# A change to a kernel

A Trainium2 kernel in raw Bass. Each change is traced through the code before it is run; then its result is given, and at the end why.

## The inputs

The reference program's inputs, by name, type and shape:

~~~text
x: float32 [64, 128, 256]
ctx_1024: float32 [64, 128, 256]
L0_xattn_Wq: float32 [256, 16]
L0_xattn_bq: float32 [16]
L0_xattn_Wout: float32 [256, 256]
L0_xattn_bout: float32 [256]
L0_ffn_w_gate: float32 [704, 256]
L0_ffn_w_up: float32 [704, 256]
L0_ffn_w_down: float32 [256, 704]
~~~

## The kernel

This version passes the check below. Parts that the changes do not touch are left out, as marked.

~~~python
import math
from contextlib import ExitStack
import concourse.bass as bass
from concourse import mybir
ALU = mybir.AluOpType
ACT = mybir.ActivationFunctionType
AX = mybir.AxisListType
F32 = mybir.dt.float32
F16 = mybir.dt.float16
BF16 = mybir.dt.bfloat16
U16 = mybir.dt.uint16
U32 = mybir.dt.uint32
P = 128
B, L, D = 64, 128, 256
DH = 16
HEADS = D // DH
FF = 704
K_TOP = 12
BLK = 16
NBX = D // BLK
# ... lines 21 to 23 left out
KC = D // P
# ... lines 25 to 30 left out
TINY = 1e-12
EXP16, ONE16 = 0x7F80, 0x3F80
HALF16 = 0x0040
MAGIC16 = 6 * 128
STICKY = 1.0 + 2.0 ** -9
ANCHOR_FLOOR = 1.6 * 512.0
ANCHOR_BIAS = math.sqrt(ANCHOR_FLOOR)
ANCHOR_SLOPE = math.sqrt(math.sqrt(1024.0) - ANCHOR_BIAS) / 1.95
TINY_FLOOR = 2.0 ** -100
X_SCALE = 2.0 ** 11
QT = 4
# ... lines 42 to 47 stand in the diff
N_GU = len(SEGS) - 2
W_FIRST = 2
NP = B // 2
IH = BLK // 2
RUN_H, RUN_X = 2 * NBH, 2 * NBX
K_H, K_HQ, K_XQ, K_W, K_R = 3, 3, 4, 4, 3
NS = 2 * (NBH + NBX)
SC0 = -2
DA = D + 1
FIRST, END = -4, NP + 4
A_BANK = (4, 6, 0, 1)
PICK_BANK = (2, 3, 5, 7)
N_PIECES = 4
def need(eng, sem, count):
    if not isinstance(count, int) or count > 0:
        eng.wait_ge(sem, count)
def high_half(ap):
    return ap.bitcast(U16).rearrange("p (n two) -> p n two", two=2)[:, :, 1]
def build(nc, x, ctx, wq, bq, wout, bout, w_gate, w_up, w_down, out):
    es = ExitStack()
    with es:
        def sb(name, shape, dt=F32):
            return es.enter_context(nc.sbuf_tensor(name, shape, dt))
        def sem(name):
            return es.enter_context(nc.semaphore(name))
        g_dram = nc.dram_tensor("g_scratch", [P, 2 * P], F32, kind="Internal").ap()
        w_dram = nc.dram_tensor("w_scratch", [P, 2 * P], F32, kind="Internal").ap()
        a_dram = nc.dram_tensor("a_scratch", [B * ROWS8, DA], F32, kind="Internal").ap()
        xs = sb("xs", [P, B, D])
        ident = sb("ident", [P, P])
        ident16 = sb("ident16", [P, P], F16)
        ones = sb("ones", [P, P])
# ... lines 80 to 86 stand in the diff
        guT = [sb(f"guT_{part}", [P, KC, 2 * FF], F16) for part in ("hi", "lo")]
        dT_hi = sb("dT_hi", [P, DCH, D], F16)
        dT_lo = sb("dT_lo", [P, LOCH, D], F16)
        w_raw = sb("w_raw", [P, WCOLS])
        w_bm = sb("w_bm", [P, WCOLS // BLK])
        w_rs = sb("w_rs", [P, WCOLS // BLK])
        w_s = sb("w_s", [P, WCOLS // BLK])
        w_q = [sb(f"w_q_{part}", [P, WCOLS], F16) for part in ("hi", "lo")]
        w_max = sb("w_max", [P, 2])
        w_pow = sb("w_pow", [P, 2])
        w_inv = sb("w_inv", [P, 2])
        w_fac = sb("w_fac", [P, 2])
        inv_gu = sb("inv_gu", [P, 1])
        inv_out = sb("inv_out", [P, 1])
        h_in = sb("h_in", [P, 1])
        out_fac = sb("out_fac", [P, 1])
        tiny = sb("tiny", [P, NS])
        root = sb("root", [P, 1])
        h_tmp = sb("h_tmp", [P, 2])
        ctx_sb = sb("ctx_sb", [P, AHEAD, QT, D])
        a_bst = sb("a_bst", [P, 2, QT, 6])
# ... lines 108 to 118 stand in the diff
        dg = sb("dg", [P, P])
        corr = sb("corr", [P, 3, P + 4])
        top = sb("top", [P, 2, 8])
        nmx = sb("nmx", [P, 1])
        tsum = sb("tsum", [P, 2])
        wexp = sb("wexp", [P, P])
        w2 = sb("w2", [P, P])
        cT = sb("cT", [P, P])
        wp = sb("wp", [P, 2, DA])
        a_sb = sb("a_sb", [P, 4, DA])
        m_sum = sb("m_sum", [P, 3])
        neg_mean = sb("neg_mean", [P, B])
        s_nm = sb("s_nm", [P, 2, 2])
        s_sq = sb("s_sq", [P, 2, 2])
        s_ve = sb("s_ve", [P, 2, 2])
        s_r = sb("s_r", [P, 2, 2])
        s_nmr = sb("s_nmr", [P, 2, 2])
        bm = sb("bm", [P, 3, NS])
        sh = sb("sh", [P, 2, 2 * NS], BF16)
        sl = sb("sl", [P, 2, 2 * NS], F16)
        hb = sb("hb", [P, 2 * FF])
        y_h = sb("y_h", [P, 2 * FF])
        h_t = sb("h_t", [P, 2 * FF], U16)
# ... lines 142 to 147 stand in the diff
        y_x = w_raw[:, 2 * FF + 4 * DA + 2 * D:2 * FF + 4 * DA + 4 * D]
        a_xTf = a_xT[:, :, :, :].rearrange("p a c n -> p (a c n)")
        pick = w_raw[:, 0:4 * P].rearrange("p (j l) -> p j l", j=4)
        of = a_xTf[:, 4 * D:8 * D].rearrange("p (a n) -> p a n", a=4)
        sq_out = w_raw[:, 2 * FF + 4 * DA + 4 * D:2 * FF + 4 * DA + 6 * D].rearrange("p (t n) -> p t n", t=2)
        h_g = w_q[1][:, 0:2 * FF].bitcast(U16)
        z_y = w_raw[:, 2 * FF:4 * FF]
        z_c = w_q[1][:, 2 * FF:4 * FF].bitcast(U16)
        z_t = w_q[1][:, 4 * FF:6 * FF].bitcast(U16)
        ctx16 = ctx_sb[:, :, :, :].rearrange("p a t d -> p (a t d)").bitcast(F16)
        hq = ctx16[:, 0:8 * FF].rearrange("p (a t n) -> p a t n", a=2, t=2)
        xq = ctx16[:, 8 * FF:8 * FF + 8 * D].rearrange("p (a t w n) -> p a t w n", a=2, t=2, w=2)
        d_prod = ctx16[:, 4 * FF:8 * FF].bitcast(F32)
        hqT = sb("hqT", [P, 4, DCH, P], F16)
        xqT = a_xTf[:, 0:4 * D].bitcast(F16).rearrange("p (a c n) -> p a c n", a=2, n=P)
        a_cT = hqT[:, :, :, :].rearrange("p a c n -> p (a c n)").bitcast(F32)[:, 0:4 * QT * P].rearrange(
            "p (a c n) -> p a c n", a=2, n=P)
        ps = es.enter_context(nc.psum_tensor("ps", [P, 8, 512], F32))
        def bank(k):
            return ps[:, k, :]
        def bank16(k):
            return ps[:, k, :].bitcast(F16).rearrange("p (c n) -> p c n", n=P)
        s = {n: sem(n) for n in (
# ... lines 171 to 177 stand in the diff
            "hT0", "hT1", "hT2", "hT3", "xT0", "xT1", "gate_done", "gu_done", "sil_done", "d_done")}
        x_loaded = [s["x_loaded0"], s["x_loaded1"], s["x_loaded2"], s["x_loaded3"]]
        c_loaded = [s["c_loaded0"], s["c_loaded1"], s["c_loaded2"], s["c_loaded3"]]
        stored = [s["stored0"], s["stored1"], s["stored2"], s["stored3"]]
        a_io = [s["a_io0"], s["a_io1"], s["a_io2"], s["a_io3"]]
        hT = [s["hT0"], s["hT1"], s["hT2"], s["hT3"]]
        xT = [s["xT0"], s["xT1"]]
        attn_loaded = [s["attn_loaded0"], s["attn_loaded1"]]
        def gu_out(i):
            p = i % 2
# ... lines 188 to 223 left out
        for part in range(2):
            for kc in range(KC):
# ... lines 226 to 231 left out
        EARLY, GU_FILLS = 4, 2 * 2 * KC
        def evacuate_weights(eng, fills):
            for f in fills:
                kind, part, a, b = FILLS[f]
                eng.wait_ge(s["w_tr"], f + 1)
                src = bank16(f % 4 if f < GU_FILLS else 6 + f % 2)
                if kind == "gu":
                    last = eng.activation(guT[part][:, a, b * FF:(b + 1) * FF].rearrange("p (ih c il) -> p c ih il", ih=IH, il=2),
                                          src.rearrange("p c n -> p (c n)")[:, b * (FF % P):b * (FF % P) + FF].rearrange(
                                              "p (c ih il) -> p c ih il", ih=IH, il=2), ACT.Copy)
                else:
                    flat = src.rearrange("p c n -> p (c n)")
                    whole = b - 1 if part == 1 and a + b == LOCH else b
                    dst = (dT_hi if part == 0 else dT_lo)[:, a:a + b, :].rearrange("p c n -> p (c n)")
                    if whole < b:
                        eng.activation(dst[0:HALF, whole * D:b * D], flat[0:HALF, whole * D:b * D], ACT.Copy)
                    last = eng.activation(dst[:, 0:whole * D], flat[:, 0:whole * D], ACT.Copy)
                last.then_inc(s["w_ev"], 1)
        block = es.enter_context(nc.Block())
        @block.sync
        def _(sp):
            def load_x(i):
                if i >= AHEAD:
                    sp.wait_ge(s["stats"], 2 * (i - AHEAD + 1))
                sp.dma_start(xs[:, QT * i:QT * (i + 1), :], x[QT * i:QT * (i + 1)].rearrange("b l d -> l b d")
                             ).then_inc(x_loaded[i % AHEAD], 16)
            def load_c(i):
                if i >= AHEAD:
                    sp.wait_ge(s["trc"], 2 * (i - AHEAD + 1))
                sp.dma_start(ctx_sb[:, i % AHEAD], ctx[QT * i:QT * (i + 1)].rearrange("b l d -> l b d")
                             ).then_inc(c_loaded[i % AHEAD], 16)
            load_x(0)
# ... lines 264 to 272 stand in the diff
                c0, r0 = m * (whole + 1), m * half
                sp.dma_start(w_raw[:, c0 * D:(c0 + whole) * D].rearrange("p (c n) -> p c n", n=D),
                             w[r0:r0 + whole * P].rearrange("(c p) n -> p c n", p=P)).then_inc(s["w_loaded"], 16)
                sp.dma_start(w_raw[m * half:m * half + half, whole * D:(whole + 1) * D], w[(1 - m) * whole * P:(1 - m) * whole * P + half]
                             ).then_inc(s["w_loaded"], 16)
            for i in range(2, NQ):
                if i == NQ - 2:
                    down_v = w_raw[:, 256 * GU_CH:WCOLS].rearrange("p (c n) -> p c n", n=FF)
                    sp.dma_start(down_v, w_down.rearrange("(c p) n -> p c n", p=P)).then_inc(s["d_loaded"], 16)
                load_x(i)
                load_c(i)
            sp.dma_start(bout_bc[:, 0:D], bout.rearrange("(a n) -> a n", a=1).broadcast_to([P, D])
                         ).then_inc(s["late_loaded"], 16)
            sp.dma_start(wout_sb[:, :, 0:D], wout.rearrange("(c p) n -> p c n", p=P)).then_inc(s["late_loaded"], 16)
            sp.wait_ge(s["g_ev"], 1)
            sp.dma_start(g_dram.rearrange("p (a n) -> p a n", a=2), g2[:, :].unsqueeze(1).broadcast_to([P, 2, P])).then_inc(s["g_io"], 16)
            sp.wait_ge(s["g_io"], 16)
            sp.dma_start(dg[:, :], bass.AP(g_dram.tensor, 0, [[2 * P + 1, P], [1, P]])).then_inc(s["g_io"], 16)
            sp.wait_ge(s["t_steps"], 7)
            sp.dma_start(w_dram.rearrange("p (a n) -> p a n", a=2), w2[:, :].unsqueeze(1).broadcast_to([P, 2, P])).then_inc(s["t_io"], 16)
            sp.wait_ge(s["t_io"], 16)
            sp.dma_start(cT[:, :], bass.AP(w_dram.tensor, P, [[2 * P - 1, P], [1, P]])).then_inc(s["t_io"], 16)
            def load_attn(n):
                if n >= 4:
                    sp.wait_ge(s["x1_done"], n - 1)
                if n == 2 or n % (NP // 4) == 0:
                    sp.wait_ge(a_io[n // (NP // 4)], 16)
                for t in range(2):
                    row = (2 * n + t) * ROWS8 * DA
                    sp.dma_start(attn[:, n % 2, t, :], bass.AP(a_dram.tensor, row, [[0, HEADS], [DA, ROWS8], [1, DA]])
                                 ).then_inc(attn_loaded[n % 2], 16)
            def turn_h(i):
                if i // 2 == NP - 1:
                    sp.wait_ge(s["z_done"], i % 2 + 1)
                else:
                    if i // 2 >= NP - 3:
                        sp.wait_ge(s["z_lo"], i // 2 - NP + 4)
                    else:
                        sp.wait_ge(s["loh"], i + 1)
                    sp.wait_ge(s["h4_steps"], K_HQ * (i // 2 + 1))
                need(sp, s["d_done"], i - 3)
                sp.dma_start_transpose(hqT[:, i % 4, :, :], hq[:, (i // 2) % 2, i % 2, :]).then_inc(hT[i % 4], 16)
            def turn_x(n):
                sp.wait_ge(s["x4_steps"], K_XQ * (n + 1))
                need(sp, s["gu_done"], 2 * (n - 1))
                sp.dma_start_transpose(xqT[:, n % 2, :, :], xq[:, n % 2].rearrange("p t w n -> p (t w n)")).then_inc(xT[n % 2], 16)
            def store(i):
                sp.wait_ge(s["o_done"], i + 1)
                sp.dma_start(out[i], of[:, i % 4, :]).then_inc(stored[i % 4], 16)
            def store_attn(g):
                sp.wait_ge(s["t_steps"], 12 + g)
                sp.dma_start(a_dram[P * g:P * (g + 1), :], a_sb[:, g, :]).then_inc(a_io[g], 16)
# ... lines 325 to 346 left out
            for p in range(4):
                sp.wait_ge(stored[p], 4 * B)
        @block.gpsimd
        def _(pool):
            pool.memset(wq_sb[:], 0.0).then_inc(s["consts"], 1)
            pool.memset(bq_col[:], 0.0).then_inc(s["consts"], 1)
            pool.memset(ident[:], 0.0).then_inc(s["consts"], 1)
            pool.memset(ones[:], 1.0).then_inc(s["consts"], 1)
# ... lines 355 to 359 left out
            pool.affine_select(out=ident[:], in_=ident[:], compare_op=ALU.not_equal, fill=1.0, base=0,
                               pattern=[[-1, P]], channel_multiplier=1).then_inc(s["consts"], 1)
            pool.wait_ge(s["consts"], 6)
            pool.tensor_copy(ident16[:], ident[:]).then_inc(s["consts"], 1)
            def w_lo(g):
                pool.wait_ge(s["w_hi"], g + 1)
                if g + 1 < N_GU:
                    pool.wait_ge(s["w_steps"], finish_at(g + 1) + 3)
                pool.tensor_tensor(chunks_of(w_q[1], g), runs_of(g), chunks_of(w_q[0], g), ALU.subtract
                                   ).then_inc(s["w_lo"], 1)
# ... lines 370 to 381 stand in the diff
                if i + 2 < NQ:
                    rstd_a(i + 2)
                if turn(i - 3) is not None:
                    w_lo(turn(i - 3))
            pool.wait_ge(s["w_split"], 3 * N_GU)
            pool.memset(pick[:, :, :], 0.0).then_inc(s["pick_set"], 1)
            pool.wait_ge(s["pick_set"], 1)
            pool.affine_select(out=pick.rearrange("p j (h r) -> p j h r", r=ROWS8), in_=pick.rearrange("p j (h r) -> p j h r", r=ROWS8),
                               compare_op=ALU.not_equal, fill=1.0, base=0, pattern=[[-ROWS8, 4], [0, HEADS], [-1, ROWS8]],
                               channel_multiplier=1).then_inc(s["pick_set"], 1)
            w_lo(N_GU)
            w_lo(N_GU + 1)
            def last_low_scales(t):
# ... lines 395 to 398 left out
                pool.tensor_tensor(sl[:, 0, cols].rearrange(two, two=2),
                                   bm[:, 1, t * NBH:(t + 1) * NBH].unsqueeze(2).broadcast_to([P, NBH, 2]),
                                   sh[:, 0, cols].rearrange(two, two=2), ALU.subtract).then_inc(s["z_sl"], 1)
            def low_h(j):
# ... lines 403 to 406 left out
                for t in range(2):
                    pool.tensor_tensor(
                        hq[:, j % 2, t, FF:2 * FF].rearrange("p (ih r) -> p ih r", ih=IH),
                        h_g.bitcast(F16).rearrange("p (ih t r) -> p t ih r", ih=IH, t=2)[:, t],
                        sl[:, (j + 1) % 2, t * RUN_H:(t + 1) * RUN_H].unsqueeze(1).broadcast_to([P, IH, RUN_H]),
                        ALU.mult).then_inc(s["loh"], 1)
            def low_scales(st):
                if scaled(st):
# ... lines 415 to 422 left out
                    pool.tensor_tensor(sl[:, st % 2, 2 * n0:2 * n1].rearrange(two, two=2),
                                       bm[:, 1, n0:n1].unsqueeze(2).broadcast_to([P, n1 - n0, 2]),
                                       sh[:, st % 2, 2 * n0:2 * n1].rearrange(two, two=2), ALU.subtract).then_inc(s["sl"], 1)
            for st in range(FIRST, END):
# ... lines 427 to 439 left out
                if pair_ok(n):
                    pool.wait_ge(s["sq_done"], n + 1)
                    need(pool, s["xn_ready"], n - 1)
                    pool.tensor_scalar(s_ve[:, n % 2], s_sq[:, n % 2], 1.0 / D, LN_EPS, ALU.mult, ALU.add).then_inc(s["pool_st"], 1)
# ... lines 444 to 446 left out
                    pool.tensor_tensor(s_nmr[:, n % 2], s_nm[:, n % 2], s_r[:, n % 2], ALU.mult).then_inc(s["pool_st"], 1)
# ... lines 448 to 450 left out
                if pair_ok(n) and n >= 2:
# ... lines 452 to 457 left out
                    pool.tensor_tensor(x1, x1, attn[:, n % 2, :, 0:D], ALU.add)
                    pool.tensor_tensor(s_nm[:, n % 2], neg_mean[:, 2 * n:2 * n + 2], attn[:, n % 2, :, D], ALU.add
                                       ).then_inc(s["x1_done"], 1)
        @block.scalar
        def _(act):
            def w_hi(g):
                act.wait_ge(s["w_steps"], finish_at(g) + 3)
                act.activation(chunks_of(w_q[0], g), runs_of(g), ACT.Copy).then_inc(s["w_hi"], 1)
            def split(t, c, y, done, at, unit):
                top = high_half(y).bitcast(BF16)
                act.activation(c.bitcast(BF16), top, ACT.Square, scale=ANCHOR_SLOPE * unit).then_inc(done, 1)
                act.activation(t.bitcast(F16), top, ACT.Copy, scale=STICKY * unit).then_inc(done, 1)
# ... lines 470 to 475 left out
                    act.wait_ge(s["root_set"], 1)
                split(scratch(h_t, g), scratch(h_c, g), scratch(y_h, g), s["w_split"], 3 * g, 1.0)
            def evac_x(i, u):
                act.wait_ge(s["trx"], 2 * i + u + 1)
                need(act, s["proj"], i - 1)
                act.activation(a_xT[:, i % 2, QT * u:QT * (u + 1), :].rearrange("p c n -> p (c n)"), bank(u), ACT.Copy
                               ).then_inc(s["evx"], 1)
            def evac_c(i, u):
                act.wait_ge(s["trc"], 2 * i + u + 1)
                need(act, s["proj"], i - 1)
# ... lines 486 to 512 stand in the diff
            w_hi(N_GU)
            w_hi(N_GU + 1)
            act.preload_act_table(ACT.Silu)
            def silu(i):
                act.wait_ge(s["gate_done"], i + 1)
                act.activation(sil[:, i % 2, :], gu_out(i)[:, 0:FF], ACT.Silu, scale=inv_gu[:, 0:1]).then_inc(s["sil_done"], 1)
            def residual(i):
                act.wait_ge(s["d_done"], i + 1)
                need(act, stored[i % 4], 16 * (i // 4))
                act.activation(of[:, i % 4, :], bank(6 + i % 2)[:, 0:D], ACT.Copy, scale=inv_out[:, 0:1]).then_inc(s["o_done"], 1)
            def last_split(t):
# ... lines 524 to 526 left out
                act.activation(sh[:, 0, cols].rearrange(two, two=2),
                               bm[:, 1, t * NBH:(t + 1) * NBH].unsqueeze(2).broadcast_to([P, NBH, 2]), ACT.Copy).then_inc(s["z_sh"], 1)
# ... lines 529 to 532 left out
                act.activation(tt.bitcast(F16), top, ACT.Copy, scale=STICKY * X_SCALE).then_inc(s["z_split"], 1)
                act.wait_ge(s["z_split"], 3 * t + 1)
                act.activation(c.bitcast(BF16), c.bitcast(BF16), ACT.Square, bias=root[:, 0:1]).then_inc(s["z_split"], 1)
            def normalise_x(e):
                if pair_ok(e):
                    act.wait_ge(s["pool_st"], K_R * (e + 1))
                    need(act, s["yx_done"], e - 1)
                    for t in range(2):
                        last = act.activation(xn[:, e % 2, t * D:(t + 1) * D], xs[:, 2 * e + t, :], ACT.Identity,
                                              scale=s_r[:, e % 2, t:t + 1], bias=s_nmr[:, e % 2, t:t + 1])
                    last.then_inc(s["xn_ready"], 1)
            def square_x(b):
                if pair_ok(b):
# ... lines 546 to 548 left out
                    for t in range(2):
                        last = act.activation(sq_out[:, t, :], xs[:, 2 * b + t, :], ACT.Square, bias=s_nm[:, b % 2, t:t + 1],
                                              accum_out=s_sq[:, b % 2, t:t + 1])
                    last.then_inc(s["sq_done"], 1)
            def scale_high(st):
                if scaled(st):
# ... lines 555 to 559 left out
                    act.activation(sh[:, st % 2, 2 * n0:2 * n1].rearrange("p (b two) -> p b two", two=2),
                                   bm[:, 1, n0:n1].unsqueeze(2).broadcast_to([P, n1 - n0, 2]), ACT.Copy
# ... lines 562 to 616 left out
        def _(pe):
            pe.wait_ge(s["consts"], 7)
            def turn_c(i, u):
                if u == 0:
                    pe.wait_ge(c_loaded[i % AHEAD], 16 * (i // AHEAD + 1))
                need(pe, s["evc"], 2 * (i - 1) + u + 1)
                for t in range(2):
                    for c in range(KC):
                        last = pe.transpose(bank(2 + u)[:, (2 * t + c) * P:(2 * t + c + 1) * P],
                                            ctx_sb[:, i % AHEAD, 2 * u + t, c * P:(c + 1) * P], ident[:, :])
                last.then_inc(s["trc"], 1)
            def turn_x(i, u):
                if u == 0:
                    pe.wait_ge(x_loaded[i % AHEAD], 16 * (i // AHEAD + 1))
                need(pe, s["evx"], 2 * (i - 1) + u + 1)
                for t in range(2):
                    for c in range(KC):
                        last = pe.transpose(bank(u)[:, (2 * t + c) * P:(2 * t + c + 1) * P],
# ... lines 635 to 676 stand in the diff
                if i == W_FIRST:
# ... lines 678 to 689 stand in the diff
            def transpose_weights(f):
                kind, part, a, b = FILLS[f]
                need(pe, s["w_ev"], f - 3 if f < GU_FILLS else f - 1)
                dst = bank16(f % 4 if f < GU_FILLS else 6 + f % 2)
                if kind == "gu":
                    chunks = range(0, FF // P + 1) if b == 0 else range(FF // P, GU_CH)
                    for k, c in enumerate(chunks):
                        last = pe.transpose(dst[:, k, :], w_q[part][:, 256 * c + P * a:256 * c + P * (a + 1)], ident16[:, :])
                else:
                    for k in range(b):
                        for dc in range(2):
# ... lines 701 to 705 left out
                                pieces = [(0, c * P - FF, P)]
                            elif c == LOCH - 1:
                                pieces = [(0, FF - HALF, HALF)]
                            else:
                                pieces = [(0, c * P, P)]
                            for at, col, m in pieces:
                                last = pe.transpose(dst[at:at + m, 2 * k + dc, :],
                                                    w_q[part][:, o + col:o + col + m], ident16[:, :])
                last.then_inc(s["w_tr"], 1)
            for f in range(EARLY):
# ... lines 716 to 725 stand in the diff
            pe.wait_ge(s["late_loaded"], 32)
# ... lines 727 to 733 stand in the diff
                for h in range(2):
                    if g == 0:
                        pe.wait_ge(s["t_steps"], 10 + h)
                    last = pe.matmul(bank(A_BANK[g])[:, 0:DA], v_rows[:, P * g:P * (g + 1), h], wp[:, h, :],
                                     start=(h == 0), stop=(h == 1))
                last.then_inc(s["t_pe"], 1)
                if g == 1:
                    pe.wait_ge(s["t_steps"], 12)
                    pe.wait_ge(s["pick_set"], 2)
                    for j in range(4):
                        pe.matmul(bank(PICK_BANK[j])[:, 0:DA], pick[:, j, :], a_sb[:, 0, :], start=True, stop=True).then_inc(s["picked"], 1)
            def gu_bank(i, k):
                n0, n1 = 512 * k, min(512 * (k + 1), 2 * FF)
                dst = gu_out(i)[:, n0:n1]
                xt = xqT[:, (i // 2) % 2, 4 * (i % 2):4 * (i % 2) + 4, :]
                for c in range(KC):
                    pe.matmul(dst, xt[:, c, :], guT[0][:, c, n0:n1], start=(c == 0), stop=False)
                    pe.matmul(dst, xt[:, c, :], guT[1][:, c, n0:n1], start=False, stop=False)
                    last = pe.matmul(dst, xt[:, KC + c, :], guT[0][:, c, n0:n1], start=False, stop=(c == KC - 1))
                return last
            def down(j):
                dst = bank(6 + j % 2)[:, 0:D]
                pe.wait_ge(hT[j % 4], 16 * (j // 4 + 1))
                need(pe, s["o_done"], j - 1)
                for c in range(DCH):
                    pe.matmul(dst, hqT[:, j % 4, c, :], dT_hi[:, c, :], start=(c == 0), stop=False)
                    if c < LOCH:
                        pe.matmul(dst, hqT[:, j % 4, c, :], dT_lo[:, c, :], start=False, stop=False)
                pe.matmul(dst, ident_out[:, :], xs[:, j, :], start=False, stop=True).then_inc(s["d_done"], 1)
# ... lines 763 to 769 left out
            for _ in range(28):
                pe.matmul(bank(4)[:, 0:P], ones[:, :], ident[:, :], start=True, stop=True)
# ... lines 772 to 792 left out
        def _(dve):
# ... lines 794 to 800 left out
            def w_segment(g):
# ... lines 802 to 808 left out
                dve.tensor_tensor(y.rearrange(runs, ih=IH, il=2),
                                  w_raw[:, o:o + n].rearrange("p (b ih il) -> p ih b il", ih=IH, il=2),
                                  w_rs[:, b0:b0 + nb].unsqueeze(1).unsqueeze(3).broadcast_to(shape), ALU.mult).then_inc(ws, 1)
                if g in (0, N_GU):
                    cols, part = cols_of(g)
                    dve.wait_ge(ws, at + 1)
                    dve.tensor_scalar(w_s[:, cols], w_s[:, cols], w_fac[:, part:part + 1], DOWN, ALU.mult, ALU.mult)
            def w_finish(g):
# ... lines 817 to 829 left out
                dve.tensor_tensor(product(g).rearrange(runs, ih=IH, il=2),
                                  c.bitcast(F16).rearrange(runs, ih=IH, il=2),
                                  w_s[:, b0:b0 + nb].unsqueeze(1).unsqueeze(3).broadcast_to(shape), ALU.mult).then_inc(ws, 1)
            def stats_a(i):
                dve.wait_ge(x_loaded[i % AHEAD], 16 * (i // AHEAD + 1))
                need(dve, s["pool_a"], 2 * (i - 1))
                for t in range(QT):
                    last = dve.bn_stats(a_bst[:, i % 2, t, :], xs[:, QT * i + t, :])
                last.then_inc(s["stats"], 1)
                dve.wait_ge(s["stats"], 2 * i + 1)
# ... lines 840 to 854 stand in the diff
                dve.wait_ge(s["d_loaded"] if part else s["w_loaded"], 16 if part else 16 * N_PIECES)
                dve.tensor_reduce(w_bm[:, cols], w_raw[:, BLK * cols.start:BLK * cols.stop].rearrange("p (b i) -> p b i", i=BLK),
                                  AX.X, ALU.max, apply_absolute_value=True).then_inc(ws, 1)
                dve.wait_ge(ws, at + 1)
                dve.tensor_reduce(w_max[:, part:part + 1], w_bm[:, cols], AX.X, ALU.max).then_inc(ws, 1)
                dve.tensor_scalar(w_s[:, cols], w_bm[:, cols], SIXTH, TINY, ALU.mult, ALU.max).then_inc(ws, 1)
                dve.wait_ge(ws, at + 3)
                dve.reciprocal(w_rs[:, cols], w_s[:, cols]).then_inc(ws, 1)
            def w_largest(part, src):
                dve.wait_ge(s["w_spread"], part + 1)
                dve.tensor_reduce(w_pow[:, part:part + 1], src, AX.X, ALU.max).then_inc(s["w_pool"], 1)
            def w_scales(part):
                one = slice(part, part + 1)
                at = part * (seg_at(N_GU - 1) + K_W)
                dve.wait_ge(s["w_pool"], part + 1)
                dve.tensor_scalar(w_pow[:, one].bitcast(U32), w_pow[:, one].bitcast(U32), 0x7F800000, None, ALU.bitwise_and
                                  ).then_inc(ws, 1)
                dve.wait_ge(ws, at + 5)
                dve.tensor_scalar(w_inv[:, one], w_pow[:, one], 2.0 ** -50, 2.0 ** -13, ALU.max, ALU.mult).then_inc(ws, 1)
                dve.wait_ge(ws, at + 6)
                dve.reciprocal(w_fac[:, one], w_inv[:, one]).then_inc(ws, 1)
            dve.memset(root[:, :], ANCHOR_BIAS).then_inc(s["root_set"], 1)
            stats_a(0)
# ... lines 878 to 884 stand in the diff
                last = dve.tensor_copy(qT[:, k, P:P + 1], bq_col[:, :])
            last.then_inc(s["q_bias"], 1)
            w_prepare(0)
            for i in range(NQ):
                if i + 2 < NQ:
# ... lines 890 to 897 stand in the diff
                    w_finish(turn(i - 1))
                if turn(i) is not None:
# ... lines 900 to 906 stand in the diff
            w_segment(N_GU + 1)
            cs = s["c_steps"]
            dve.tensor_scalar(inv_gu[:, :], w_inv[:, 0:1], DOWN / X_SCALE, None, ALU.mult)
            dve.tensor_scalar(h_tmp[:, 0:1], w_fac[:, 0:1], w_fac[:, 0:1], 2.0 ** (-5 - 26), ALU.mult, ALU.mult).then_inc(cs, 1)
            dve.tensor_scalar(h_tmp[:, 1:2], w_inv[:, 0:1], w_inv[:, 0:1], 2.0 ** (5 + 26), ALU.mult, ALU.mult).then_inc(cs, 1)
            dve.wait_ge(cs, 2)
            dve.memset(tiny[:, :], TINY * X_SCALE)
            dve.tensor_scalar(h_in[:, 0:1], h_tmp[:, 0:1], inv_gu[:, 0:1], DOWN / X_SCALE, ALU.mult, ALU.mult).then_inc(cs, 1)
            dve.wait_ge(cs, 3)
            dve.tensor_scalar(tiny[:, 0:RUN_H], tiny[:, 0:RUN_H], h_tmp[:, 0:1], 1.0 / X_SCALE, ALU.mult, ALU.mult).then_inc(cs, 1)
# ... lines 917 to 919 left out
            dve.tensor_reduce(m_sum[:, 0:2], wout_sb[:, :, 0:D], AX.X, ALU.add)
            dve.tensor_reduce(m_sum[:, 2:3], bout_bc[:, 0:D], AX.X, ALU.add).then_inc(s["m_sums"], 1)
            dve.wait_ge(s["m_sums"], 1)
            dve.tensor_scalar(wout_sb[:, :, D], m_sum[:, 0:2], -1.0 / D, None, ALU.mult)
            dve.tensor_scalar(bout_bc[:, D:DA], m_sum[:, 2:3], -1.0 / D, None, ALU.mult).then_inc(s["m_sums"], 1)
# ... lines 925 to 927 left out
            dve.tensor_scalar(corr[:, 0, 0:P], bank(4)[:, 0:P], 1.0 / (B * DH), None, ALU.mult).then_inc(ts, 1)
# ... lines 929 to 932 left out
            dve.tensor_scalar(nmx[:, :], top[:, 0, 0:1], -1.0, None, ALU.mult).then_inc(ts, 1)
# ... lines 934 to 940 left out
            dve.scalar_tensor_tensor(out=w2[:, :], in0=corr[:, 2, 0:P], scalar=-big, in1=wexp[:, :],
                                     op0=ALU.is_equal, op1=ALU.mult).then_inc(ts, 1)
            dve.wait_ge(ts, 7)
            dve.tensor_reduce(tsum[:, 0:1], w2[:, :], AX.X, ALU.add).then_inc(ts, 1)
            dve.wait_ge(ts, 8)
            dve.reciprocal(tsum[:, 1:2], tsum[:, 0:1]).then_inc(ts, 1)
            dve.wait_ge(s["trc"], 2 * NQ)
            w_finish(N_GU)
            w_finish(N_GU + 1)
            for h in range(2):
                dve.wait_ge(s["t_pe"], 2 + h)
                dve.wait_ge(ts, 9)
                dve.tensor_scalar(wp[:, h, :], bank(5 + 2 * h)[:, 0:DA], tsum[:, 1:2], None, ALU.mult).then_inc(ts, 1)
            for g in range(4):
                dve.wait_ge(s["t_pe"], 4 + g)
                dve.tensor_tensor(a_sb[:, g, :], bank(A_BANK[g])[:, 0:DA], bout_bc[:, :], ALU.add).then_inc(ts, 1)
                if g < 2:
# ... lines 958 to 961 left out
                    dve.tensor_tensor(x1, x1, part[:, :, 0:D], ALU.add)
                    dve.tensor_tensor(s_nm[:, g, :], neg_mean[:, 2 * g:2 * g + 2], part[:, :, D], ALU.add).then_inc(s["x1_done"], 1)
            dve.tensor_scalar(inv_out[:, :], w_inv[:, 1:2], h_tmp[:, 1:2], None, ALU.mult).then_inc(cs, 1)
# ... lines 965 to 967 left out
            dve.wait_ge(s["trx"], 2 * NQ)
            dve.tensor_scalar(ident_out[:, :], ident[:, :], out_fac[:, 0:1], None, ALU.mult).then_inc(s["id_out"], 1)
            hs, sc, h4, x4 = s["h_steps"], s["sc_steps"], s["h4_steps"], s["x4_steps"]
            runs = "p (ih b il) -> p ih b il"
            def gate_up(i):
# ... lines 973 to 978 left out
                dve.scalar_tensor_tensor(out=h_v, in0=gu_out(i)[:, FF:2 * FF].rearrange(split, ih=IH), scalar=h_in[:, 0:1],
                                         in1=sil[:, i % 2, :].rearrange(split, ih=IH), op0=ALU.mult, op1=ALU.mult
                                         ).then_inc(hs, 1)
            def times_runs(dst, q, scale, n):
                return dve.tensor_tensor(dst.rearrange("p t (ih r) -> p ih t r", ih=IH),
                                         q.bitcast(F16).rearrange("p (ih t r) -> p ih t r", ih=IH, t=2),
                                         scale.rearrange("p (t r) -> p t r", t=2).unsqueeze(1).broadcast_to([P, IH, 2, n]), ALU.mult)
            def last_scale(t):
# ... lines 987 to 993 left out
                dve.scalar_tensor_tensor(out=bm[:, 1, cols], in0=bm[:, 0, cols], scalar=SIXTH * X_SCALE, in1=tiny[:, cols],
                                         op0=ALU.mult, op1=ALU.max).then_inc(s["z_scale"], 1)
                dve.wait_ge(s["z_scale"], 2 * t + 1)
                dve.reciprocal(bm[:, 2, cols], bm[:, 1, cols]).then_inc(s["z_scale"], 1)
            def last_y(t):
                dve.wait_ge(s["z_scale"], 2 * t + 2)
                dve.tensor_tensor(tile_of(z_y, t).rearrange("p ih (b il) -> p ih b il", il=2),
                                  tile_of(hb[:, :], t).rearrange("p ih (b il) -> p ih b il", il=2),
                                  bm[:, 2, t * NBH:(t + 1) * NBH].unsqueeze(1).unsqueeze(3).broadcast_to([P, IH, NBH, 2]), ALU.mult
                                  ).then_inc(s["z_y"], 1)
            def last_grid(t):
# ... lines 1005 to 1011 left out
                dst = hq[:, (NP - 1) % 2, t]
                for part, scale in ((0, sh), (1, sl)):
                    if part:
                        dve.wait_ge(s["z_sl"], t + 1)
                    last = dve.tensor_tensor(dst[:, part * FF:(part + 1) * FF].rearrange("p (ih r) -> p ih r", ih=IH), c.bitcast(F16),
                                             scale[:, 0, t * RUN_H:(t + 1) * RUN_H].unsqueeze(1).broadcast_to([P, IH, RUN_H]), ALU.mult)
                last.then_inc(s["z_done"], 1)
# ... lines 1019 to 1047 left out
            def scaling_x(xb):
                need(dve, s["x_split"], 3 * xb)
                dve.tensor_tensor(y_x.rearrange(runs, ih=IH, il=2),
                                  xn[:, xb % 2, :].rearrange("p (b ih il) -> p ih b il", ih=IH, il=2),
                                  bm[:, 2, RUN_H:NS].unsqueeze(1).unsqueeze(3).broadcast_to([P, IH, 2 * NBX, 2]), ALU.mult
                                  ).then_inc(s["yx_done"], 1)
            def scaling_h(j):
                need(dve, s["h_split"], 3 * j)
                dve.tensor_tensor(y_h[:, :].rearrange(runs, ih=IH, il=2), hb[:, :].rearrange(runs, ih=IH, il=2),
                                  bm[:, 2, 0:RUN_H].unsqueeze(1).unsqueeze(3).broadcast_to([P, IH, 2 * NBH, 2]), ALU.mult
# ... lines 1058 to 1062 left out
            def scales(st):
                if scaled(st):
# ... lines 1065 to 1070 left out
                    dve.scalar_tensor_tensor(out=bm[:, 1, n0:n1], in0=bm[:, 0, n0:n1], scalar=SIXTH * X_SCALE, in1=tiny[:, n0:n1],
                                             op0=ALU.mult, op1=ALU.max).then_inc(sc, 1)
# ... lines 1073 to 1136 left out
def kernel(**inputs):
# ... lines 1138 to 1147 left out
    args.append(nc.dram_tensor("out_0_dram", (B, L, D), _mybir.dt.float32, kind="ExternalOutput").ap())
# ... lines 1149 to 1151 left out
~~~

## The check

Each version is built for the chip and then run in the instruction-level simulator with its race detector on. The run must end, and the outputs must be finite and agree with the reference within bounds. A version can fail by a data race, a semaphore race, a deadlock, NaN or inf, wrong values, a read of memory that it has not written, or a refusal by the build. The simulator fills memory that was never written with NaN and refuses most reads of bytes that still belong to an earlier tile. The race detector takes semaphore waits and drains, with what follows from them, as order. Queue order serves between TensorE's matmuls and transposes, except in the row-tile case below; on another engine it does not order a compute instruction's write after an earlier compute instruction's read, whatever the distance. It also counts as data races, when nothing orders them, two engines on one PSUM bank and 32-partition quadrant, reads included; two matmuls from different row tiles of one tiling mode into one bank and quadrant; and two Pool instructions in which different Q7 cores both read or both write the same 16 partitions, the cores being counted from each operand's start partition. A wait on an engine's compute instruction covers its earlier compute instructions. Most reads of SBUF or PSUM bytes last written under another tensor's name are refused, padding included.

## Change 1, to the kernel above

~~~diff
--- before.py
+++ after.py
@@ -42,6 +42,8 @@
 NQ = B // QT
 AHEAD = 4
 SLOT = P // QT
+NO = NQ // 2
+PAD = SLOT + DH
 GU_CH = 2 * FF // P
 SEGS = [(256 * c, 256 * min(2, GU_CH - c)) for c in range(0, GU_CH, 2)] + [(256 * GU_CH + FF * j, FF) for j in range(2)]
 WCOLS = 256 * GU_CH + 2 * FF
@@ -80,7 +82,7 @@
         eps_sb = sb("eps_sb", [P, QT])
         neg_one = sb("neg_one", [P, QT])
         neg_half = sb("neg_half", [P, QT])
-        wq_sb = sb("wq_sb", [P, KC, SLOT])
+        wq_sb = sb("wq_sb", [P, KC, PAD])
         bq_col = sb("bq_col", [P, 1])
         bout_bc = sb("bout_bc", [P, DA])
         wout_sb = sb("wout_sb", [P, 2, DA])
@@ -108,11 +110,11 @@
         a_mv = sb("a_mv", [P, 2, QT, 2])
         a_ve = sb("a_ve", [P, 2, QT])
         a_r = sb("a_r", [P, 2, QT])
+        a_rb = sb("a_rb", [P, 2, QT, 2, DH])
         ident_out = sb("ident_out", [P, P])
-        wq_x = sb("wq_x", [P, KC, SLOT])
+        wq_x = sb("wq_x", [P, KC, PAD])
         a_xT = sb("a_xT", [P, 2, 2 * QT, P])
         qT = sb("qT", [P, 2, P + 1])
-        kT = sb("kT", [P, 2, P])
         v_all = sb("v_all", [P, B * DH])
         g2 = sb("g2", [P, P])
         g_bias = sb("g_bias", [P, 1])
@@ -142,6 +144,7 @@
         h_c = sb("h_c", [P, 2 * FF], U16)
         x_t = sb("x_t", [P, 2 * D], U16)
         x_c = sb("x_c", [P, 2 * D], U16)
+        kT = a_sb[:, :, :].rearrange("p g n -> p (g n)")[:, 0:NO * P].rearrange("p (o n) -> p o n", n=P)
         sil = w_raw[:, 0:2 * FF].rearrange("p (a n) -> p a n", a=2)
         attn = w_raw[:, 2 * FF:2 * FF + 4 * DA].rearrange("p (a t n) -> p a t n", a=2, t=2)
         xn = w_q[0][:, :].bitcast(F32)[:, 0:4 * D].rearrange("p (a n) -> p a n", a=2)
@@ -171,7 +174,7 @@
             "w_loaded", "d_loaded", "c_steps", "small_loaded", "late_loaded", "x_loaded0", "x_loaded1", "x_loaded2", "x_loaded3",
             "c_loaded0", "c_loaded1", "c_loaded2", "c_loaded3", "attn_loaded0", "attn_loaded1",
             "stored0", "stored1", "stored2", "stored3", "consts", "w_steps", "w_pool", "w_spread", "w_lo", "w_hi", "w_split", "root_set", "w_tr", "w_ev",
-            "stats", "pool_a", "wq_sum", "r_ev", "wq_mid", "trx", "trc", "evx", "evc", "proj", "qk_ev", "v_tr", "v_ev",
+            "stats", "pool_a", "r_wide", "wq_sum", "r_ev", "wq_mid", "trx", "trc", "evx", "evc", "proj", "octet", "k_ev", "qk_ev", "v_tr", "v_ev",
             "q_bias", "g_done", "g_col", "g_ev", "g_io", "t_steps", "t_pe", "t_exp", "t_io", "a_io0", "a_io1", "a_io2", "a_io3", "m_sums", "pick_set", "picked",
             "x1_done", "sq_done", "pool_st", "xn_ready", "x_max", "sc_steps", "sh_done", "sl", "x_split", "yx_done", "x4_steps",
             "h_steps", "h_split", "yh_done", "h4_steps", "loh", "z_lo", "z_scale", "z_sh", "z_sl", "z_y", "z_split", "z_grid", "z_done", "o_done", "id_out",
@@ -264,9 +267,9 @@
             load_c(0)
             load_x(1)
             sp.wait_ge(s["consts"], 2)
-            sp.dma_start(wq_sb[:, :, 0:DH], wq.rearrange("(c p) n -> p c n", p=P)).then_inc(s["small_loaded"], 16)
-            for t in range(QT):
-                sp.dma_start(bq_col[SLOT * t:SLOT * t + DH, :], bq.rearrange("(n a) -> n a", a=1)).then_inc(s["small_loaded"], 16)
+            sp.dma_start(wq_sb[:, :, DH:2 * DH], wq.rearrange("(c p) n -> p c n", p=P)).then_inc(s["small_loaded"], 16)
+            for t in range(2 * QT):
+                sp.dma_start(bq_col[DH * t:DH * (t + 1), :], bq.rearrange("(n a) -> n a", a=1)).then_inc(s["small_loaded"], 16)
             load_c(1)
             half, whole = FF - FF // P * P, FF // P
             for m, w in enumerate((w_gate, w_up)):
@@ -370,12 +373,15 @@
             def rstd_a(i):
                 p = i % 2
                 pool.wait_ge(s["stats"], 2 * (i + 1))
-                need(pool, s["proj"], i - 1)
                 nm = neg_mean[:, QT * i:QT * (i + 1)]
                 pool.tensor_tensor(nm, a_mv[:, p, :, 0], neg_one[:, :], ALU.mult)
                 pool.tensor_tensor(a_ve[:, p], a_mv[:, p, :, 1], eps_sb[:, :], ALU.add).then_inc(s["pool_a"], 1)
                 pool.wait_ge(s["pool_a"], 2 * i + 1)
                 pool.tensor_tensor(a_r[:, p], a_ve[:, p], neg_half[:, :], ALU.pow).then_inc(s["pool_a"], 1)
+                pool.wait_ge(s["pool_a"], 2 * i + 2)
+                need(pool, s["octet"], i // 2 - 1)
+                pool.tensor_copy(a_rb[:, (i // 2) % 2, :, i % 2, :], a_r[:, p].unsqueeze(2).broadcast_to([P, QT, DH])
+                                 ).then_inc(s["r_wide"], 1)
             rstd_a(0)
             rstd_a(1)
             for i in range(NQ):
@@ -486,27 +492,29 @@
                 act.activation(a_cT[:, i % 2, QT * u:QT * (u + 1), :].rearrange("p c n -> p (c n)"), bank(2 + u), ACT.Copy
                                ).then_inc(s["evc"], 1)
             def keep_v(g):
-                act.wait_ge(s["v_tr"], QT * (g + 1))
-                n = QT * QT
-                act.activation(v_all[:, n * DH * g:n * DH * (g + 1)].rearrange("p (t d) -> p t d", d=DH),
-                               bank(6).rearrange("p (t d) -> p t d", t=n)[:, :, 0:DH], ACT.Copy).then_inc(s["v_ev"], 1)
+                act.wait_ge(s["v_tr"], g + 1)
+                n = NO // 2
+                for e in range(2):
+                    last = act.activation(
+                        v_all[:, :].rearrange("p (o e t d) -> p e o t d", e=2, t=QT, d=DH)[:, e, n * g:n * (g + 1)],
+                        bank(6 - g).rearrange("p (o t e d) -> p e o t d", t=QT, e=2, d=DH)[:, e], ACT.Copy)
+                last.then_inc(s["v_ev"], 1)
             for i in range(NQ):
                 for u in range(2):
                     evac_c(i, u)
                     evac_x(i, u)
-                if i % QT == 2 and i > QT:
-                    keep_v(i // QT - 1)
                 if turn(i) is not None:
                     w_split(turn(i))
                 if turn(i - 2) is not None:
                     w_hi(turn(i - 2))
-            act.wait_ge(s["g_done"], NQ)
+            act.wait_ge(s["g_done"], NO)
             act.activation(g_bias[:, :], bank(7)[:, P:P + 1], ACT.Copy).then_inc(s["g_col"], 1)
             act.wait_ge(s["g_col"], 1)
             act.activation(g2[:, :], bank(7)[:, 0:P], ACT.Identity, bias=g_bias[:, 0:1]).then_inc(s["g_ev"], 1)
-            keep_v(NQ // QT - 1)
             w_split(N_GU)
             w_split(N_GU + 1)
+            for g in range(2):
+                keep_v(g)
             act.wait_ge(s["t_steps"], 3)
             act.activation(wexp[:, :], corr[:, 0, 0:P], ACT.Exp, bias=nmx[:, 0:1]).then_inc(s["t_exp"], 1)
             evacuate_weights(act, range(GU_FILLS))
@@ -635,42 +643,50 @@
                                             xs[:, QT * i + 2 * u + t, c * P:(c + 1) * P], ident[:, :])
                 last.then_inc(s["trx"], 1)
             def project(i):
-                need(pe, s["qk_ev"], i - 1)
-                for which, src, w, moved in ((1, a_cT, wq_sb, s["evc"]), (0, a_xT, wq_x, s["evx"])):
+                o, e = i // 2, i % 2
+                if e == 0:
+                    need(pe, s["k_ev"], o)
+                    need(pe, s["qk_ev"], o - 1)
+                for dst, src, w, moved in ((bank(6), a_cT, wq_sb, s["evc"]), (bank(4 + o % 2), a_xT, wq_x, s["evx"])):
                     pe.wait_ge(moved, 2 * (i + 1))
                     for c in range(KC):
                         for t in range(QT):
-                            last = pe.matmul(bank(4 + i % 2)[SLOT * t:SLOT * (t + 1), which * P:(which + 1) * P], w[:, c, :],
-                                             src[:, i % 2, KC * t + c, :], start=(c == 0), stop=(c == KC - 1),
+                            last = pe.matmul(dst[SLOT * t:SLOT * (t + 1), 0:P], w[:, c, DH * (1 - e):DH * (1 - e) + SLOT],
+                                             src[:, i % 2, KC * t + c, :], start=(e == 0 and c == 0), stop=(e == 1 and c == KC - 1),
                                              tile_position=(0, SLOT * t))
-                pe.wait_ge(s["pool_a"], 2 * (i + 1))
-                for t in range(QT):
-                    last = pe.matmul(bank(4 + i % 2)[SLOT * t:SLOT * (t + 1), 2 * P:3 * P],
-                                     a_r[:, i % 2, t:t + 1].broadcast_to([P, SLOT]), ident[:, :], start=True, stop=True,
-                                     tile_position=(0, SLOT * t))
                 last.then_inc(s["proj"], 1)
+                if e == 1:
+                    pe.wait_ge(s["r_wide"], 2 * (o + 1))
+                    for t in range(QT):
+                        last = pe.matmul(bank(4 + o % 2)[SLOT * t:SLOT * (t + 1), P:2 * P],
+                                         a_rb[:, o % 2, t, :, :].rearrange("p e d -> p (e d)"), ident[:, :], start=True, stop=True,
+                                         tile_position=(0, SLOT * t))
+                    last.then_inc(s["octet"], 1)
             def spread_largest(part, dst):
                 pe.wait_ge(s["w_steps"], 2 + part * (seg_at(N_GU - 1) + K_W))
                 pe.matmul(dst, w_max[:, part:part + 1].broadcast_to([P, P]), ident[:, :], start=True, stop=True
                           ).then_inc(s["w_spread"], 1)
-            def correlate(i):
-                if i == 0:
+            def correlate(o):
+                if o == 0:
                     pe.wait_ge(s["w_pool"], 1)
-                pe.wait_ge(s["qk_ev"], i + 1)
-                if i == 0:
+                pe.wait_ge(s["qk_ev"], o + 1)
+                if o == 0:
                     pe.wait_ge(s["q_bias"], 1)
-                pe.matmul(bank(7)[:, 0:P + 1], kT[:, i % 2, :], qT[:, i % 2, :], start=(i == 0), stop=(i == NQ - 1)
+                pe.matmul(bank(7)[:, 0:P + 1], kT[:, o, :], qT[:, o % 2, :], start=(o == 0), stop=(o == NO - 1)
                           ).then_inc(s["g_done"], 1)
-                need(pe, s["v_ev"], i // QT)
-                pe.transpose(bank(6)[:, P * (i % QT):P * (i % QT + 1)], kT[:, i % 2, :], ident[:, :]).then_inc(s["v_tr"], 1)
+            def turn_v(g):
+                n = NO // 2
+                for o in range(n):
+                    last = pe.transpose(bank(6 - g)[:, P * o:P * (o + 1)], kT[:, n * g + o, :], ident[:, :])
+                last.then_inc(s["v_tr"], 1)
             for i in range(NQ):
                 for u in range(2):
                     turn_c(i, u)
                     turn_x(i, u)
                 if i == 0:
-                    pe.wait_ge(s["small_loaded"], 16 * (1 + QT))
+                    pe.wait_ge(s["small_loaded"], 16 * (1 + 2 * QT))
                     for c in range(KC):
-                        last = pe.matmul(bank(7)[:, 0:SLOT], ones[:, :], wq_sb[:, c, :], start=(c == 0), stop=(c == KC - 1))
+                        last = pe.matmul(bank(7)[:, 0:PAD], ones[:, :], wq_sb[:, c, :], start=(c == 0), stop=(c == KC - 1))
                     last.then_inc(s["wq_sum"], 1)
                 if i == 1:
                     pe.wait_ge(s["wq_mid"], 1)
@@ -678,12 +694,13 @@
                     spread_largest(0, bank(7)[:, 0:P])
                 if i >= 1:
                     project(i - 1)
-                if i >= 2:
-                    correlate(i - 2)
+                if i >= 3 and i % 2 == 1:
+                    correlate((i - 3) // 2)
             project(NQ - 1)
-            correlate(NQ - 2)
             spread_largest(1, bank(4)[:, 3 * P:4 * P])
-            correlate(NQ - 1)
+            correlate(NO - 1)
+            for g in range(2):
+                turn_v(g)
             pe.wait_ge(s["w_lo"], N_GU)
             pe.wait_ge(s["evx"], 2 * NQ)
             pe.wait_ge(s["evc"], 2 * NQ)
@@ -716,10 +733,11 @@
                 transpose_weights(f)
             pe.wait_ge(s["w_pool"], 2)
             pe.wait_ge(s["g_io"], 32)
-            pe.wait_ge(s["qk_ev"], NQ)
+            pe.wait_ge(s["qk_ev"], NO)
             pe.matmul(bank(4)[:, 0:P], ones[:, :], dg[:, :], start=True, stop=True).then_inc(s["t_pe"], 1)
             for f in range(EARLY, GU_FILLS):
                 transpose_weights(f)
+            pe.wait_ge(s["v_ev"], 2)
             for _ in range(8):
                 pe.matmul(bank(6)[:, 0:P], ones[:, :], ident[:, :], start=True, stop=True)
             pe.wait_ge(s["t_io"], 32)
@@ -727,7 +745,6 @@
             pe.wait_ge(s["m_sums"], 2)
             for h in range(2):
                 pe.matmul(bank(5 + 2 * h)[:, 0:DA], cT[:, :], wout_sb[:, h, :], start=True, stop=True).then_inc(s["t_pe"], 1)
-            pe.wait_ge(s["v_ev"], NQ // QT)
             pe.wait_ge(s["w_ev"], GU_FILLS)
             v_rows = v_all[:, :].rearrange("p (n two) -> p n two", two=2)
             for g in range(4):
@@ -840,15 +857,14 @@
                 for t in range(QT):
                     last = dve.bn_aggr(a_mv[:, i % 2, t, :], a_bst[:, i % 2, t, :])
                 last.then_inc(s["stats"], 1)
-            def evac_qk(i):
-                dve.wait_ge(s["proj"], i + 1)
-                need(dve, s["g_done"], i - 1)
-                need(dve, s["v_tr"], i - 1)
-                out = bank(4 + i % 2)
-                dve.tensor_scalar(kT[:, i % 2, :], out[:, P:2 * P], bq_col[:, 0:1], None, ALU.add)
-                dve.tensor_copy(qT[:, i % 2, 0:P], out[:, 2 * P:3 * P]).then_inc(s["r_ev"], 1)
-                dve.wait_ge(s["r_ev"], i + 1)
-                dve.tensor_tensor(qT[:, i % 2, 0:P], out[:, 0:P], qT[:, i % 2, 0:P], ALU.mult).then_inc(s["qk_ev"], 1)
+            def evac_qk(o):
+                dve.wait_ge(s["octet"], o + 1)
+                need(dve, s["g_done"], o - 1)
+                out = bank(4 + o % 2)
+                dve.tensor_scalar(kT[:, o, :], bank(6)[:, 0:P], bq_col[:, 0:1], None, ALU.add).then_inc(s["k_ev"], 1)
+                dve.tensor_copy(qT[:, o % 2, 0:P], out[:, P:2 * P]).then_inc(s["r_ev"], 1)
+                dve.wait_ge(s["r_ev"], o + 1)
+                dve.tensor_tensor(qT[:, o % 2, 0:P], out[:, 0:P], qT[:, o % 2, 0:P], ALU.mult).then_inc(s["qk_ev"], 1)
             def w_prepare(part):
                 cols = cols_of(part * N_GU)[0]
                 at = part * (seg_at(N_GU - 1) + K_W)
@@ -878,7 +894,7 @@
             stats_a(1)
             dve.wait_ge(s["wq_sum"], 1)
             for c in range(KC):
-                last = dve.scalar_tensor_tensor(out=wq_x[:, c, :], in0=bank(7)[:, 0:SLOT], scalar=-1.0 / D, in1=wq_sb[:, c, :],
+                last = dve.scalar_tensor_tensor(out=wq_x[:, c, :], in0=bank(7)[:, 0:PAD], scalar=-1.0 / D, in1=wq_sb[:, c, :],
                                                 op0=ALU.mult, op1=ALU.add)
             last.then_inc(s["wq_mid"], 1)
             for k in range(2):
@@ -890,8 +906,8 @@
                     stats_a(i + 2)
                 if i == 0:
                     w_largest(0, bank(7)[:, 0:P])
-                if i >= 1:
-                    evac_qk(i - 1)
+                if i >= 2 and i % 2 == 0:
+                    evac_qk(i // 2 - 1)
                 if i == W_FIRST:
                     w_scales(0)
                 if turn(i - 1) is not None:
@@ -900,7 +916,7 @@
                     w_segment(turn(i))
                 if i == NQ - 2:
                     w_prepare(1)
-            evac_qk(NQ - 1)
+            evac_qk(NO - 1)
             w_largest(1, bank(4)[:, 3 * P:4 * P])
             w_scales(1)
             w_segment(N_GU)
~~~

### Trace

1. Hunks in order.
 - Constants: NO = NQ//2 = 8, PAD = 32+16 = 48.
 - `wq_sb` and `wq_x` go from 32 to 48 columns; `a_rb` [P,2,4,2,16] is new; `kT` stops being a tensor and becomes a view of `a_sb`.
 - Semaphores `r_wide`, `octet` and `k_ev` are added.
 - SP: `wq` lands in columns 16:32, and `bq` in eight 16-row pieces.
 - Pool `rstd_a`: the `proj` wait goes; a broadcast copy into `a_rb` is added.
 - ACT: `keep_v` runs twice, after the splits, from banks 6 and 5; `g_done` target is NO.
 - PE: `project` accumulates over two i in bank 6 (K) and bank 4+o%2 (Q); `correlate` goes per octet; `turn_v` is new; the `v_ev` wait moves up.
 - DVE: `evac_qk` goes per octet; `wq_x` uses PAD.

2. Layout of the padded weights. `memset(wq_sb[:], 0.0)` precedes the DMA by `consts` 2, so columns are 0:16 zero, 16:32 wq, 32:48 zero. The slice `DH * (1 - e)` gives 16:48 for e=0 (wq, then zeros) and 0:32 for e=1 (zeros, then wq). Output row 32t+16e+d therefore holds batch 8o+4e+t. In `wq_x` a zero column has sum 0 and stays 0. Values agree.

3. Do two passes accumulate correctly? `start=(e == 0 and c == 0)`, `stop=(e == 1 and c == KC - 1)`. Each t owns one quadrant. The Trainium skill's PSUM page says a first matmul clears bits over its 2 KiB bank in the quadrants written, so no other start may hit bank 6 or the Q bank between the passes. Between project(2) and project(3) PE issues turns into banks 0-3 and `correlate(0)` into bank 7. The r matmul into P:2P has start=True, but it follows the Q group's stop. Sums survive.

4. `a_rb`: partition l, columns (e d) for each t. As the stationary operand against ident, row 32t+16e+d receives a_r of batch 8o+4e+t across l, matching the Q rows. The slice `a_rb[:, o % 2, t, :, :]` is 32 contiguous fp32. `r_wide` reaches 2(o+1) only after both halves, so nothing unwritten is read.

5. The removed `proj` wait in `rstd_a`: it ordered rewriting `a_r` after PE's read. PE no longer reads `a_r`; the Pool copy does. Can rstd_a(2) overwrite `a_r[0]` or `a_ve[0]` unordered? `a_ve[0]` was read by rstd_a(0)'s pow, and `pool.wait_ge(s["pool_a"], 2 * i + 2)` then waits on that pow. `a_r[0]` is written after pool_a ≥ 5, the a_ve add of rstd_a(2), and that wait covers the earlier copy. `a_rb` reuse: rstd_a(4) has o=2 and needs octet 1, meaning octet 0's r matmuls are done. Ordered.

6. Bank rotation. project(2) (o=1, e=0) needs k_ev 1, so evac_qk(0) has read bank 6. project(4) (o=2) needs k_ev 2 and qk_ev 1, so bank 4 of octet 0 is free. project(14) needs k_ev 7 and qk_ev 6. DVE reads bank 6 only after octet o+1, whose increment follows all K matmuls.

7. `spread_largest(1, bank(4)...)` formerly sat behind correlate(NQ-2), now absent there. Could DVE still be reading bank 4 for octet 6? In the PE loop at i=15, `correlate((15 - 3) // 2)` = correlate(6) waits qk_ev 7, which is evac_qk(6). Octet 7 lies in bank 5. No collision.

8. `evac_qk` on DVE. `qT[o%2]` is rewritten after g_done ≥ o-1, i.e. correlate(o-2) done. `kT[:, o]` is written once per octet, so dropping the `v_tr` wait loses nothing. The multiply waits r_ev o+1 and takes one PSUM input.

9. Deadlock run. Pool rstd_a(0) and rstd_a(1) need no octet. DVE i=0 `w_largest` needs PE's spread at i=2, which needs project(0) at i=1 and evacuations of 0 and 1. PE i=2 project(1) needs r_wide 2: supplied. DVE i=2: stats_a(4) needs pool_a 6, given by rstd_a(2) at Pool i=0; then evac_qk(0) takes octet 1. PE i=3: project(2) needs k_ev 1, correlate(0) needs qk_ev 1. ACT evac_c(3) needs proj 2, from project(1). Pool rstd_a(6) at i=4 needs octet 2, project(3) at PE i=4, whose k_ev 1 is earlier. Middle: rstd_a(8) at Pool i=6 needs octet 3, project(5) at PE i=6; project(4) needs k_ev 2 from DVE i=4. Last: project(15), octet 8, evac_qk(7), correlate(7) with qk_ev 8, g_done 8. The body of `turn` is left out, but its use is unchanged. No cycle appears.

10. `turn_v` and `keep_v`. turn_v writes banks 6 and 5 after correlate(7), whose qk_ev 8 covers DVE's reads of both. The source columns are (o t e d), and the destination `(o e t d)` index is batch 8o+4e+t, 16 values each: the order of the old `v_all`. v_tr takes 1 per g; v_ev ends at 2. ACT reads bank 6 while PE fills bank 5, a different bank. Does PE touch 5 or 6 before ACT is done? The printed fills use banks 0-3 and the dg matmul uses bank 4; the `v_ev` 2 wait stands before the bank 6 dummies and `bank(5 + 2 * h)`. ACT reaches keep_v without needing anything after that wait: w_split(N_GU) hangs on DVE's segments, released by spread 1. Fills 4-7 need w_ev, which comes after keep_v and t_steps 3; the dg matmul for the latter is already issued.

11. `kT` over `a_sb`: 8·128 = 1024 of 1028 elements, same tensor name. DVE's first `a_sb` write waits t_pe 4, a PE matmul after every transpose and correlate, so the reads are complete.

12. Remaining. `bq` pieces: 1+8 DMAs, and PE waits 16·9 = 144, the full count. DVE reads `bq_col` after `wq_sum`, which follows it. bank 7 0:48 is read before wq_mid, and the next spread waits wq_mid. ACT on bank 7 waits g_done 8. Space: +128+128+1024-1024 = +256 bytes per partition; no total can be formed.

13. Weighing: every moved or dropped wait has a replacing chain. The riskiest access is spread 1 into bank 4, closed by correlate(6) at i=15; next is `a_sb` over `kT`, closed by t_pe. The forecast is that the version passes, with residual doubt in the left-out lines.

Verdict before the run: it passes the check (chance of passing: 87 in 100).

### Result

The version passed the check. It also gave the right result on a Trainium2 chip.

## Why change 1 passed

A near version failed with a semaphore race:

~~~text
SemaphoreRace: PE (I-3108) waits for semaphore $103 small_loaded >= 80, which can be met by SP (I-56) (incremented it to 16), SP (I-57) (incremented it to 32), SP (I-58) (incremented it to 48), SP (I-59) (incremented it to 64), SP (I-60) (incremented it to 80) and also by SP (I-60) (incremented it to 80), SP (I-61) (incremented it to 96), SP (I-62) (incremented it to 112), SP (I-63) (incremented it to 128), SP (I-64) (incremented it to 144): on hardware the wait may pass after either.
~~~

From that version to this one:

~~~diff
--- before.py
+++ after.py
@@ -685,5 +685,5 @@
                     turn_x(i, u)
                 if i == 0:
-                    pe.wait_ge(s["small_loaded"], 16 * (1 + QT))
+                    pe.wait_ge(s["small_loaded"], 16 * (1 + 2 * QT))
                     for c in range(KC):
                         last = pe.matmul(bank(7)[:, 0:PAD], ones[:, :], wq_sb[:, c, :], start=(c == 0), stop=(c == KC - 1))
~~~

The easiest place to break was the completion count on `small_loaded`. The loop `for t in range(2 * QT)` now issues eight `bq` DMAs beside the one for `wq`, nine in all, each adding 16. PE's wait became `16 * (1 + 2 * QT)` = 144, the full total, which only all nine can supply.

The near version kept `16 * (1 + QT)` = 80. Its message says I-56 to I-60 can reach 80, and that later increments up to I-64 at 144 can also stand in. The rule comes from the message and the Trainium skill's DMA page: the writes of DMAs in flight together are not ordered by their queue, and each engine posts its own +1, so a partial sum on a semaphore that such DMAs share does not say which transfer landed. PE could then read `wq_sb`, or DVE `bq_col` after `wq_sum`, too early; that stale read was not run. In the kernel before the change, five DMAs made 80 the full count.

The other new sharing also has closing waits: `need(pe, s["k_ev"], o)` for bank 6, `octet` for `a_rb`, qk_ev 7 through `correlate(6)` before the second spread into bank 4, `v_ev` 2 before bank 6 is overwritten, and `t_pe` 4 before `a_sb` overwrites `kT`.

The trace in hindsight. The forecast was right. Step 12 decided the point that the near version broke: nine DMAs, "PE waits 16·9 = 144, the full count". It gave that one line and ranked bank 4 and the `a_sb` view as riskier.

Recounted: PAD 48, batch 8o+4e+t, pool_a 5 and 6, qk_ev 7 at i=15, 1024 of 1028 elements, +256 bytes.

Step 9 took `turn` as unchanged, and step 10's claim about `w_split(N_GU)` rests partly on left-out lines. The pass settles the doubts about space and deadlock for this build; the chip run gave a right result too.

To carry over. When a change alters how many DMAs increment one semaphore, recount every wait on it: with those DMAs in flight together, only the full total shows that each of them has landed.
